# Reordering the start of the first expert layer: first weight load, value-gate products, table switch and PE filler matmuls

A Trainium2 kernel in raw Bass, reviewed for correctness before it was run.

## The reference

~~~python
import numpy as np
import jax
import jax.numpy as jnp
def _softmax(x, axis=-1):
    return jax.nn.softmax(x, axis=axis)
def _gelu(x):
    return jax.nn.gelu(x, approximate=True)
def _silu(x):
    return jax.nn.silu(x)
def _sigmoid(x):
    return jax.nn.sigmoid(x)
def _layernorm(x, axis=-1, eps=1e-05):
    m = jnp.mean(x, axis=axis, keepdims=True)
    v = jnp.var(x, axis=axis, keepdims=True)
    return (x - m) / jnp.sqrt(v + eps)
def _scatter_add(tgt, idx, src, axis=0):
    return tgt.at[idx].add(src)
def _segment_sum(src, seg, n):
    return jax.ops.segment_sum(src, seg, n)
kernel_name = 'mk_flamingo_gated_d2_seqx_r4_7173f2'
def setup_inputs(seed: int=0):
    np.random.seed(seed)
    _w = jnp.asarray
    def _rec_inputs():
        import jax
        import jax.numpy as jnp
        _rk = jax.random.key(seed)
        x = -0.000125 + 0.9999 * jax.random.normal(jax.random.fold_in(_rk, 1), (16, 128, 256), jnp.float32)
        _lenS = 128 - jax.random.randint(jax.random.fold_in(_rk, 7), (16,), 0, max(1, 128 // 4) + 1, jnp.int32)
        _lenS2 = 128 - jax.random.randint(jax.random.fold_in(_rk, 8), (16,), 0, max(1, 128 // 4) + 1, jnp.int32)
        _ctx_1024P = jax.random.normal(jax.random.fold_in(_rk, 11), (16, 16, 256), jnp.float32)
        _ctx_1024c = jax.random.dirichlet(jax.random.fold_in(_rk, 511), 0.3 * jnp.ones((16,), jnp.float32), (16, 128))
        _ctx_1024t = jnp.einsum('bsk,bkd->bsd', _ctx_1024c, _ctx_1024P)
        _ctx_1024t = _ctx_1024t * jax.lax.rsqrt(jnp.mean(jnp.square(_ctx_1024t)) + 1e-12) * 0.953939
        ctx_1024 = -1.52775e-05 + 0.999936 * (_ctx_1024t + 0.3 * jax.random.normal(jax.random.fold_in(_rk, 611), (16, 128, 256), jnp.float32))
        _validS = jnp.arange(128)[None, :] < _lenS[:, None]
        _validS2 = jnp.arange(128)[None, :] < _lenS2[:, None]
        _causal = jnp.tril(jnp.ones((128, 128), dtype=bool))
        mask_Bx1xS2_bk0 = jnp.logical_not(jnp.broadcast_to(_validS2[:, None, :], (16, 1, 128)))
        _g = jax.random.normal(jax.random.fold_in(_rk, 9001), (2, 2), jnp.float32)
        _g = jnp.sign(_g) * jnp.maximum(jnp.abs(_g), 1.0) + (_g == 0) * 1.0
        g_xattn = _g[0]
        g_ffn = _g[1]
        return (x, ctx_1024, mask_Bx1xS2_bk0, g_xattn, g_ffn)
    x, ctx_1024, mask_Bx1xS2_bk0, g_xattn, g_ffn = _rec_inputs()
    def _L0_xattn_setup():
        import jax, jax.numpy as jnp
        import numpy as np
        DECAY = 0.9
        key = jax.random.key(seed)
        k1, k2, k3 = jax.random.split(key, 3)
        B, S, D = (8, 1024, 256)
        q = jax.random.normal(k1, (B, S, D), dtype=jnp.float32)
        k = jax.random.normal(k2, (B, S, D), dtype=jnp.float32)
        v = jax.random.normal(k3, (B, S, D), dtype=jnp.float32)
        return {'q': q, 'k': k, 'v': v}
    _L0_xattn_all = _L0_xattn_setup()
    _L0_xattn_in = {k: v for k, v in _L0_xattn_all.items() if k in ()}
    del _L0_xattn_all
    def _L0_ffn_setup():
        import math
        import jax, jax.numpy as jnp
        import numpy as np
        B, T, H = (4, 512, 256)
        E, K, F = (8, 2, 512)
        CAP_FACTOR = 1.25
        def _moe_forward(x, Wg, W_in, W_out):
            b, t, h = x.shape
            xf = x.reshape(-1, h)
            S = xf.shape[0]
            C = int(math.ceil(K * S / E * CAP_FACTOR))
            logits = xf @ Wg
            probs = jax.nn.softmax(logits, axis=-1)
            top_vals, top_idx = jax.lax.top_k(probs, K)
            flat_idx = top_idx.T.reshape(-1)
            onehot = jax.nn.one_hot(flat_idx, E, dtype=jnp.int32)
            cum = jnp.cumsum(onehot, axis=0) - 1
            loc = jnp.take_along_axis(cum, flat_idx[:, None], axis=1)[:, 0]
            loc = loc.reshape(K, S).T
            keep = loc < C
            gates = top_vals * keep.astype(top_vals.dtype)
            denom = jnp.maximum(gates.sum(-1, keepdims=True), 1e-09)
            gates = gates / denom
            loc_c = jnp.where(keep, loc, C)
            e_flat = top_idx.reshape(-1)
            l_flat = loc_c.reshape(-1)
            xk = jnp.broadcast_to(xf[:, None, :], (S, K, h)).reshape(-1, h)
            xk = jnp.where(keep.reshape(-1, 1), xk, 0.0)
            buf = jnp.zeros((E, C + 1, h), x.dtype).at[e_flat, l_flat].set(xk)
            inp = buf[:, :C]
            hid = jnp.einsum('ech,ehf->ecf', inp, W_in)
            a, g = jnp.split(hid, 2, axis=-1)
            hid = jax.nn.gelu(a, approximate=False) * g
            out_e = jnp.einsum('ecf,efh->ech', hid, W_out)
            out_pad = jnp.concatenate([out_e, jnp.zeros((E, 1, h), out_e.dtype)], axis=1)
            gathered = out_pad[e_flat, l_flat].reshape(S, K, h)
            y = (gathered * gates[..., None]).sum(axis=1)
            return y.reshape(b, t, h)
        key = jax.random.key(seed)
        k1, k2, k3, k4 = jax.random.split(key, 4)
        x = jax.random.normal(k1, (B, T, H), dtype=jnp.float32)
        Wg = jax.random.normal(k2, (H, E), dtype=jnp.float32) * 0.02
        W_in = jax.random.normal(k3, (E, H, 2 * F), dtype=jnp.float32) * (1.0 / math.sqrt(H))
        W_out = jax.random.normal(k4, (E, F, H), dtype=jnp.float32) * (1.0 / math.sqrt(F))
        return {'x': x, 'Wg': Wg, 'W_in': W_in, 'W_out': W_out}
    _L0_ffn_all = _L0_ffn_setup()
    _L0_ffn_in = {k: v for k, v in _L0_ffn_all.items() if k in ('Wg', 'W_in', 'W_out')}
    del _L0_ffn_all
    def _L1_xattn_setup():
        import jax, jax.numpy as jnp
        import numpy as np
        B, S, E, D = (4, 512, 256, 256)
        NEG_INF = float('-inf')
        key = jax.random.key(seed)
        ks = jax.random.split(key, 10)
        query = jax.random.normal(ks[0], (B, S, E), dtype=jnp.float32)
        key_t = jax.random.normal(ks[1], (B, S, E), dtype=jnp.float32)
        value = jax.random.normal(ks[2], (B, S, E), dtype=jnp.float32)
        sc = 1.0 / np.sqrt(E)
        Wq = jax.random.uniform(ks[3], (D, E), jnp.float32, -sc, sc)
        bq = jax.random.uniform(ks[4], (D,), jnp.float32, -sc, sc)
        Wk = jax.random.uniform(ks[5], (D, E), jnp.float32, -sc, sc)
        bk = jax.random.uniform(ks[6], (D,), jnp.float32, -sc, sc)
        Wv = jax.random.uniform(ks[7], (D, E), jnp.float32, -sc, sc)
        bv = jax.random.uniform(ks[8], (D,), jnp.float32, -sc, sc)
        lengths = jax.random.randint(ks[9], (B, 1, 1), 1, S + 1)
        pos = jnp.arange(S)[None, None, :]
        padding_mask = pos >= lengths
        return {'query': query, 'key': key_t, 'value': value, 'Wq': Wq, 'bq': bq, 'Wk': Wk, 'bk': bk, 'Wv': Wv, 'bv': bv, 'padding_mask': padding_mask, 'look_ahead_mask': 1}
    _L1_xattn_all = _L1_xattn_setup()
    _L1_xattn_in = {k: v for k, v in _L1_xattn_all.items() if k in ('Wq', 'bq', 'Wk', 'bk', 'Wv', 'bv')}
    del _L1_xattn_all
    def _L1_ffn_setup():
        import jax, jax.numpy as jnp
        import numpy as np
        K = 2
        key = jax.random.key(seed)
        k1, k2, k3, k4 = jax.random.split(key, 4)
        B, S, D, E, F = (2, 256, 256, 8, 1024)
        x = jax.random.normal(k1, (B, S, D), dtype=jnp.float32)
        gate_w = jax.random.normal(k2, (E, D), dtype=jnp.float32) * (1.0 / np.sqrt(D))
        w1 = jax.random.normal(k3, (E, D, F), dtype=jnp.float32) * (1.0 / np.sqrt(D))
        w2 = jax.random.normal(k4, (E, F, D), dtype=jnp.float32) * (1.0 / np.sqrt(F))
        return {'x': x, 'gate_w': gate_w, 'w1': w1, 'w2': w2}
    _L1_ffn_all = _L1_ffn_setup()
    _L1_ffn_in = {k: v for k, v in _L1_ffn_all.items() if k in ('gate_w', 'w1', 'w2')}
    del _L1_ffn_all
    return {'x': x, 'ctx_1024': ctx_1024, 'mask_Bx1xS2_bk0': mask_Bx1xS2_bk0, 'g_xattn': g_xattn, 'g_ffn': g_ffn, 'L0_ffn_Wg': _L0_ffn_in['Wg'], 'L0_ffn_W_in': _L0_ffn_in['W_in'], 'L0_ffn_W_out': _L0_ffn_in['W_out'], 'L1_xattn_Wq': _L1_xattn_in['Wq'], 'L1_xattn_bq': _L1_xattn_in['bq'], 'L1_xattn_Wk': _L1_xattn_in['Wk'], 'L1_xattn_bk': _L1_xattn_in['bk'], 'L1_xattn_Wv': _L1_xattn_in['Wv'], 'L1_xattn_bv': _L1_xattn_in['bv'], 'L1_ffn_gate_w': _L1_ffn_in['gate_w'], 'L1_ffn_w1': _L1_ffn_in['w1'], 'L1_ffn_w2': _L1_ffn_in['w2']}
def reference(x, ctx_1024, mask_Bx1xS2_bk0, g_xattn, g_ffn, L0_ffn_Wg, L0_ffn_W_in, L0_ffn_W_out, L1_xattn_Wq, L1_xattn_bq, L1_xattn_Wk, L1_xattn_bk, L1_xattn_Wv, L1_xattn_bv, L1_ffn_gate_w, L1_ffn_w1, L1_ffn_w2):
    import jax
    import jax.numpy as jnp
    def _L0_xattn_ref(q, k, v):
        import jax, jax.numpy as jnp
        import numpy as np
        DECAY = 0.9
        kv = jnp.swapaxes(k * v, 0, 1)
        def step(r, kv_t):
            r = DECAY * r + kv_t
            return (r, r)
        r0 = jnp.zeros(q.shape[:1] + q.shape[2:], dtype=q.dtype)
        _, rs = jax.lax.scan(step, r0, kv)
        return q * jnp.swapaxes(rs, 0, 1)
    def _L0_ffn_ref(x, Wg, W_in, W_out):
        import math
        import jax, jax.numpy as jnp
        import numpy as np
        B, T, H = (4, 512, 256)
        E, K, F = (8, 2, 512)
        CAP_FACTOR = 1.25
        def _moe_forward(x, Wg, W_in, W_out):
            b, t, h = x.shape
            xf = x.reshape(-1, h)
            S = xf.shape[0]
            C = int(math.ceil(K * S / E * CAP_FACTOR))
            logits = xf @ Wg
            probs = jax.nn.softmax(logits, axis=-1)
            top_vals, top_idx = jax.lax.top_k(probs, K)
            flat_idx = top_idx.T.reshape(-1)
            onehot = jax.nn.one_hot(flat_idx, E, dtype=jnp.int32)
            cum = jnp.cumsum(onehot, axis=0) - 1
            loc = jnp.take_along_axis(cum, flat_idx[:, None], axis=1)[:, 0]
            loc = loc.reshape(K, S).T
            keep = loc < C
            gates = top_vals * keep.astype(top_vals.dtype)
            denom = jnp.maximum(gates.sum(-1, keepdims=True), 1e-09)
            gates = gates / denom
            loc_c = jnp.where(keep, loc, C)
            e_flat = top_idx.reshape(-1)
            l_flat = loc_c.reshape(-1)
            xk = jnp.broadcast_to(xf[:, None, :], (S, K, h)).reshape(-1, h)
            xk = jnp.where(keep.reshape(-1, 1), xk, 0.0)
            buf = jnp.zeros((E, C + 1, h), x.dtype).at[e_flat, l_flat].set(xk)
            inp = buf[:, :C]
            hid = jnp.einsum('ech,ehf->ecf', inp, W_in)
            a, g = jnp.split(hid, 2, axis=-1)
            hid = jax.nn.gelu(a, approximate=False) * g
            out_e = jnp.einsum('ecf,efh->ech', hid, W_out)
            out_pad = jnp.concatenate([out_e, jnp.zeros((E, 1, h), out_e.dtype)], axis=1)
            gathered = out_pad[e_flat, l_flat].reshape(S, K, h)
            y = (gathered * gates[..., None]).sum(axis=1)
            return y.reshape(b, t, h)
        return _moe_forward(x, Wg, W_in, W_out)
    def _L1_xattn_ref(query, key, value, Wq, bq, Wk, bk, Wv, bv, padding_mask, look_ahead_mask):
        import jax, jax.numpy as jnp
        import numpy as np
        B, S, E, D = (4, 512, 256, 256)
        NEG_INF = float('-inf')
        q = query @ Wq.T + bq
        k = key @ Wk.T + bk
        v = value @ Wv.T + bv
        scale = jnp.sqrt(jnp.asarray(q.shape[-1], q.dtype))
        qk = jnp.einsum('bqd,bkd->bqk', q, k) / scale
        if padding_mask is not None:
            qk = jnp.where(padding_mask, NEG_INF, qk)
        if look_ahead_mask:
            causal = jnp.where(jnp.tril(jnp.ones((q.shape[1], k.shape[1]), dtype=bool)), jnp.asarray(0.0, qk.dtype), jnp.asarray(NEG_INF, qk.dtype))
            qk = qk + causal
        attn = jax.nn.softmax(qk, axis=-1)
        return jnp.einsum('bqk,bkd->bqd', attn, v)
    def _L1_ffn_ref(x, gate_w, w1, w2):
        import jax, jax.numpy as jnp
        import numpy as np
        K = 2
        D = x.shape[-1]
        xt = x.reshape(-1, D)
        T = xt.shape[0]
        E = gate_w.shape[0]
        logits = jnp.einsum('td,ed->te', xt, gate_w)
        w_topk, sel = jax.lax.top_k(logits, K)
        w_topk = jax.nn.softmax(w_topk.astype(jnp.float32), axis=-1).astype(x.dtype)
        combine = jnp.zeros((T, E), dtype=x.dtype)
        combine = combine.at[jnp.arange(T)[:, None], sel].add(w_topk)
        h = jax.nn.silu(jnp.einsum('td,edf->tef', xt, w1))
        y = jnp.einsum('tef,efd->ted', h, w2)
        out = jnp.einsum('ted,te->td', y, combine)
        return out.reshape(x.shape)
    x = x + jnp.tanh(g_xattn[0]) * _L0_xattn_ref(_layernorm(x, axis=-1), ctx_1024, ctx_1024)
    x = x + jnp.tanh(g_ffn[0]) * _L0_ffn_ref(_layernorm(x, axis=-1), L0_ffn_Wg, L0_ffn_W_in, L0_ffn_W_out)
    x = x + jnp.tanh(g_xattn[1]) * _L1_xattn_ref(_layernorm(x, axis=-1), ctx_1024, ctx_1024, L1_xattn_Wq, L1_xattn_bq, L1_xattn_Wk, L1_xattn_bk, L1_xattn_Wv, L1_xattn_bv, mask_Bx1xS2_bk0, 1)
    x = x + jnp.tanh(g_ffn[1]) * _L1_ffn_ref(_layernorm(x, axis=-1), L1_ffn_gate_w, L1_ffn_w1, L1_ffn_w2)
    return x
_drawn_inputs = setup_inputs
def setup_inputs(seed=0):
    import zlib
    import numpy as np
    out = dict(_drawn_inputs(seed))
    spreads = {'g_ffn': (-1.0, 0.6)}
    factors = {'L1_xattn_Wq': 8.0,
     'L1_xattn_bq': 38.606,
     'L1_xattn_Wk': 8.0,
     'L1_xattn_bk': 64.0,
     'L1_xattn_bv': 8.0}
    for name, (base, spread) in spreads.items():
        noise = np.random.default_rng([zlib.crc32(name.encode()), seed]).standard_normal(out[name].shape)
        drawn = base * np.exp(spread * noise) if base else spread * noise
        out[name] = jnp.asarray(drawn.astype(out[name].dtype))
    for name, factor in factors.items():
        out[name] = (out[name] * factor).astype(out[name].dtype)
    return out
~~~

## The kernel before

This version passed the check below.

Parts that the change does not touch are left out, as marked.

~~~python
import math
from contextlib import ExitStack
import numpy as np
import concourse.bass as bass
from concourse import mybir
ALU = mybir.AluOpType
ACT = mybir.ActivationFunctionType
AX = mybir.AxisListType
F32 = mybir.dt.float32
F32R = mybir.dt.float32r
BF16 = mybir.dt.bfloat16
I32 = mybir.dt.int32
U32 = mybir.dt.uint32
U8 = mybir.dt.uint8
P = 128
NB, S, D = 16, 128, 256
T = NB * S
DC = D // P
E, K = 8, 2
QB = 4
NQ = NB // QB
QN = QB * P
NG = K * NB
F0 = 512
F1 = 1024
CAP = math.ceil(K * T / E * 1.25)
CT = CAP // P
TILES0 = E * CT
PAIRS = (CT + 1) // 2
# ... lines 30 to 32 left out
NA = max(TILES0, 2 * PAIRS1)
SLOTS1 = 4
GROUPS = 4
HALF = CAP // 2
FB0 = F0 // P
FB1 = F1 // P
PIECES = 4
STEPS0 = 2 * FB0
DG = D + K
LN_EPS = 1e-5
NEG = -1.0e30
WIN = DC * 2 * F0
WOUT0 = F0 // P * D
WOUT1 = F1 // P * D
SCALE = 1.0 / math.sqrt(D)
# ... lines 48 to 53 left out
CF_W = _at
CB = {"before": (0, P), "ones": (P, 2 * P), "group": (2 * P, 2 * P + NG)}
CB_W = 2 * P + NG
MAP_PARTS = 4
MAP_BLOCKS = 3
def constants():
# ... lines 60 to 67 left out
    put("reset", np.tile(np.arange(NG) > 0, E)[None, :])
# ... lines 69 to 79 left out
def build(nc, x, ctxt, mask, g_xattn, g_ffn, wg0, w_in, w_out, wq, bq, wk, bk, wvT, wv, bvc, bv, wg1T, w1, w2, cf_d, out):
    with ExitStack() as ctx:
        def sb(name, shape, dt=F32):
            return ctx.enter_context(nc.sbuf_tensor(name, shape, dt))
        def sem(name):
            return ctx.enter_context(nc.semaphore(name))
        xn_rows = [nc.dram_tensor(f"xn_rows{layer}", [T, width], F32) for layer, width in ((0, D), (1, DG))]
        y_rows = nc.dram_tensor("y_rows", [K * T + NA * P, D], F32)
# ... lines 88 to 170 left out
        def psum(name):
            return ctx.enter_context(nc.psum_tensor(name, [P, 2, 512], F32))
        PA, PB, PC, PD = psum("PA"), psum("PB"), psum("PC"), psum("PD")
# ... lines 174 to 181 left out
        def wout_half(k):
            return slice(WIN + k * WOUT0 // 2, WIN + (k + 1) * WOUT0 // 2)
        def tiles_of(pair):
            return ((0, 1), (2,), (3, 4))[pair]
        def bank0(pair):
            return PB[:, pair % 2, 0:len(tiles_of(pair)) * D].rearrange("p (t c n) -> p t c n", c=DC, n=P)
        def pair_at(x, pair):
            at = tiles_of(pair)
            return x[:, :, at[0] * P:(at[-1] + 1) * P].rearrange("p c (t n) -> p t c n", n=P)
# ... lines 191 to 262 left out
        def logits_at(q):
            return (PD, PC)[q // 2][:, q % 2, 0:QB * E]
        def vg_at(q):
            return (PA, PD)[q // 2][:, q % 2, 0:QB * E]
        EV2 = {}
# ... lines 268 to 271 left out
        VAR, COEF, XN = {}, {}, {}
# ... lines 273 to 284 left out
        TAB_EXPERT, TAB_SPLIT, TAB_LANDED, TAB_NUMBER = range(4)
# ... lines 286 to 307 left out
        def _(sp):
# ... lines 309 to 319 left out
                        sp.dma_start(wqkv[:, n, :, :], w.rearrange("(c p) d -> p c d", p=P)).then_inc(small_in, 16)
                    for n, b in enumerate((bq, bk, bvc)):
                        sp.dma_start(bqk[:, n, :], b).then_inc(small_in, 16)
                    sp.dma_start(bvb[:, :], bv.partition_broadcast(P)).then_inc(small_in, 16)
                    for n, w in enumerate((wg0, wg1T)):
                        sp.dma_start(wg[:, n, :, 0:E], w.rearrange("(c p) e -> p c e", p=P)).then_inc(small_in, 16)
            sp.dma_start(wv_rows, wv.rearrange("(c p) d -> p c d", p=P)).then_inc(wv_in, 16)
            sp.dma_start(mask8[:, :], mask.rearrange("b o s -> (b o s)").partition_broadcast(P)).then_inc(mask_in, 16)
            def load(layer, wanted, first):
                src, n = ((w_in_v, w_out_v), (w1_v, w2_v))[layer][1 - first], (DC, (FB0, FB1)[layer])[1 - first]
                dst = raw[:, 0:WIN] if first else raw[:, WIN:WIN + (WOUT0, WOUT1)[layer]]
                sp.dma_start(dst.rearrange("p (c f) -> p c f", c=n), src[wanted])\
                    .then_inc((win_in if first else wout_in)[layer], 16)
            load(0, 0, False)
            sp.wait_ge(zero_ready, 1)
            for n in range(K * NQ):
                sp.dma_start(tiles(y_rows, n * QN, QB), ys[:, 0:QB, :]).then_inc(zero_out, 16)
            for q in range(NQ):
                sp.wait_ge(xn_ready, XN[1, q])
                sp.dma_start(tiles(xn_rows[0], q * QN, QB), xn[:, q % 2]).then_inc(xn_out0[q % 2], 16)
            sp.wait_ge(ret_done, NQ)
            load(0, 0, True)
            sp.wait_ge(xt0_done, PAIRS)
            for e in range(1, E):
                for hi, lo, first in ((win_hi[0], win_lo[0], True), (wout_hi[0], wout_lo[0], False)):
                    sp.wait_ge(hi, 2 * e)
                    sp.wait_ge(lo, 2 * e)
                    load(0, e, first)
            def fetch(q):
                for k in range(K):
                    sp.dma_start(yk(q, k), tiles(y_rows, k * T + q * QN, QB)).then_inc(y_in[q], 16)
            for hi, lo, first in ((win_hi[0], win_lo[0], True), (wout_hi[0], wout_lo[0], False)):
                sp.wait_ge(hi, 2 * E)
                sp.wait_ge(lo, 2 * E)
                load(1, 0, first)
            for s in range(2 * CT):
                sp.wait_ge(s0_out[s], 16 * E // 2)
            for q in range(NQ):
                if q >= 2:
                    sp.wait_ge(yk_used, q - 1)
# ... lines 360 to 369 left out
            with sp.Fori(0, PAIRS1) as j:
                changes = sp.value_load(tabi[0:1, TAB_LANDED, bass.ds(j, 1)], min_val=0, max_val=16 * (E + 1))
                with sp.If(changes > 0):
                    e = sp.value_load(tabi[0:1, TAB_EXPERT, bass.ds(j, 1)], min_val=0, max_val=E - 1)
                    need = sp.value_load(tabi[0:1, TAB_SPLIT, bass.ds(j, 1)], min_val=1,
                                         max_val=PIECES * (PAIRS1 + 1))
                    for hi, lo, first in ((win_hi[1], win_lo[1], True), (wout_hi[1], wout_lo[1], False)):
                        sp.wait_ge(hi, need)
                        sp.wait_ge(lo, need)
                        load(1, e, first)
        @block.gpsimd
        def _(pool):
            pool.memset(ys[:, 0:QB, :], 0.0).then_inc(zero_ready, 1)
            for t in range(NQ):
                pool.wait_ge(ctx_in[t], 16)
                if t >= 2:
                    pool.wait_ge(ret_done, t - 1)
                pool.tensor_tensor(cx2[:, t % 2], cx[:, t * QB:(t + 1) * QB, :], cx[:, t * QB:(t + 1) * QB, :],
                                   ALU.mult).then_inc(sq_ready, 1)
                if t == 0:
# ... lines 390 to 392 left out
                    for k in range(DC):
                        pool.tensor_tensor(bv_wide[:, k, :], c("ones"), bqk[:, 2, k:k + 1].broadcast_to([P, P]),
                                           ALU.mult).then_inc(wide_ready, 1)
            def value_bias(n):
                pool.wait_ge(evac_done, EV1["v", n // QB])
                ins = pool.tensor_tensor(vv[:, n, :], vv[:, n, :], bvb[:, :], ALU.add)
                if n % QB == QB - 1:
                    ins.then_inc(v_ready, 1)
# ... lines 401 to 464 left out
            def gate1(p):
                for j in (2 * p, 2 * p + 1):
# ... lines 467 to 471 left out
                    pool.wait_ge(pool_chain, gate_step + j + 1)
                    pool.tensor_tensor(at, at, at_row[:, D:D + 1], ALU.add).then_inc(slot_gate_ready, 1)
                    pool.wait_ge(slot_gate_ready, j + 1)
            def scatter1(p):
                for j in (2 * p, 2 * p + 1):
                    pool.wait_ge(y1_evac, 4 + j + 1)
                    pool.indirect_dma_start(out, bass.IndirectOffsetOnAxis(ap=row_o[:, j:j + 1], axis=0),
                                            ys[:, j % SLOTS1, :], None, compute_op=ALU.add).then_inc(s1_out[j % 2], 16)
            def free1(p):
                for t in range(2):
# ... lines 482 to 507 left out
        def _(act):
# ... lines 509 to 512 left out
            def root(n, q, scale=1.0):
                if (n, q) != (3, NQ - 2):
                    act.wait_ge(var_ready, VAR[n, q] - ((n, q) == (3, NQ - 1)))
                m = place(n, q)
                act.activation(lnv[:, m, :], mv[:, m, :, 1], ACT.Ln, bias=c("eps"), scale=scale).then_inc(ln_ready, 1)
                act.wait_ge(ln_ready, VAR[n, q])
                act.activation(rstd[:, m, :], lnv[:, m, :], ACT.Exp, scale=-0.5).then_inc(sd_ready, 1)
# ... lines 520 to 547 left out
            def value_weights_out():
                act.wait_ge(evac_ready, EV1["wv", 0])
                act.activation(flat(wvg[:, :, :]), wvg_psum, ACT.Copy).then_inc(evac_done, 1)
            def normalise1(q):
                if q >= 2:
# ... lines 553 to 583 left out
            def win0(e, k):
                act.wait_ge(win_in[0], e * 16 + 16)
                act.activation(whi[:, k * 2 * F0:(k + 1) * 2 * F0], raw[:, k * 2 * F0:(k + 1) * 2 * F0], ACT.Copy)\
                    .then_inc(win_hi[0], 1)
            def wout0(e, k):
                act.wait_ge(wout_in[0], e * 16 + 16)
                act.activation(whi[:, wout_half(k)], raw[:, wout_half(k)], ACT.Copy).then_inc(wout_hi[0], 1)
            def xt0(e, pair):
                act.wait_ge(xt0_done, e * PAIRS + pair + 1)
                act.activation(pair_at(xhi, pair), bank0(pair), ACT.Copy).then_inc(xt0_hi, 1)
            def hid0(e, first=False):
                for s in range(STEPS0 + 1):
                    if s == 2:
                        xt0(e, 2)
                    if s < STEPS0:
                        act.wait_ge(hid0_done, e * STEPS0 + s + 1)
                        act.wait_ge(h0_lo, e * STEPS0 + s + 1)
                        act.activation(ga[:, s % 4, :], (PA, PC)[s % 2][:, 0, 0:HALF], ACT.Gelu)\
                            .then_inc(gelu_done, 1)
                    if s >= 1:
                        act.wait_ge(hid0_used, e * STEPS0 + s + 2)
                        act.activation(hid_at(hhi, s - 1), ga[:, (s - 1) % 4, :], ACT.Copy).then_inc(h0_hi, 1)
                    if s in (2, 4) and not first:
                        wout0(e, s // 2 - 1)
            def evac0(par, e, tiles_now):
                for t in tiles_now:
                    act.wait_ge(y0_done, e * CT + t + 1)
                    act.wait_ge(ys0_free, e * CT + t + 1)
                    act.activation(ys[:, par * CT + t, :], PD[:, (par * CT + t) % 2, 0:D], ACT.Copy)\
                        .then_inc(y0_evac, 1)
            def out0(par, e):
                evac0(par, e, [0])
                win0(e + 1, 0)
                xt0(e + 1, 0)
                xt0(e + 1, 1)
                evac0(par, e, [1])
                win0(e + 1, 1)
                evac0(par, e, range(2, CT))
            part_part(0)
            for k in range(DC):
                win0(0, k)
            act.wait_ge(e_arg, 1)
            act.activation(lg[:, :, :], lg[:, :, :], ACT.Exp)
            act.activation(rr[:, 1, :], rr[:, 0, :], ACT.Exp).then_inc(e_ready, 1)
            values_out(1)
            for k in range(2):
                wout0(0, k)
            act.activation(warm[:, 0:1], c("eps"), ACT.Gelu)
            act.sem_inc(y0_evac, 2)
            for pair in range(PAIRS - 1):
                xt0(0, pair)
            hid0(0, first=True)
            out0(0, 0)
            with act.Fori(0, E // 2 - 1) as i:
                for par in (1, 0):
                    e = i * 2 + 2 - par
                    hid0(e)
                    out0(par, e)
            hid0(E - 1)
            evac0(1, E - 1, range(CT))
            context_out(2)
            context_out(3)
            act.preload_act_table_set("natural_log_exp_and_others")
            def split1(arrived, count, done, piece, now=range(PIECES)):
                act.wait_ge(arrived, count)
                for n in now:
                    act.activation(piece(whi, n), piece(raw, n), ACT.Copy).then_inc(done, 1)
            split1(win_in[1], 16, win_hi[1], piece_in)
            def rows_turned(q):
                act.wait_ge(evac2_ready, EV2["xT2", q])
# ... lines 654 to 726 left out
            part_part(1)
            act.activation(warm[:, 1:2], c("eps"), ACT.Silu)
            split1(wout_in[1], 16, wout_hi[1], piece_out)
            def landed(p):
# ... lines 731 to 797 left out
        def _(dve):
# ... lines 799 to 835 left out
            def retained(q):
                dve.wait_ge(xn0_ready, q + 1)
                dve.wait_ge(ret_done, q + 1)
                rows = flat(xn0[q % 2])
                link(dve.scalar_tensor_tensor(rows, rows, tg[:, 0:1], flat(retained_at(q)[:, :, :]), ALU.mult,
                                              ALU.mult))
                dve.sem_inc(ret_used, 1)
            def added(q):
                xq = flat(xs[:, q * QB:(q + 1) * QB, :])
                link(dve.tensor_tensor(xq, xq, flat(xn0[q % 2]), ALU.add))
                dve.sem_inc(x1_ready, 1)
            norm0(0)
            dve.wait_ge(cf_in, 16)
            link(dve.tensor_copy(group_wide[:, :, :], c("group").unsqueeze(2).broadcast_to([P, NG, NA])))
            coefs(0, 0)
            dve.wait_ge(tanh_ready, 1)
# ... lines 852 to 862 left out
            link(dve.tensor_tensor(wg[:, :, :, 0:E], wg[:, :, :, 0:E],
                                   wg_mean[:, :, :].unsqueeze(2).broadcast_to([P, 2, DC, E]), ALU.add))
            dve.sem_inc(wg_ready, 1)
            norm_stats(1, 1)
# ... lines 867 to 883 left out
            def one_hots(layer):
                link(dve.tensor_copy(eidx[:, :].rearrange("p (k b) -> p k b", k=K),
                                     topi[:, :, 0:K].rearrange("p b k -> p k b")))
                link(dve.tensor_tensor(oh[:, :, :], eidx[:, :].unsqueeze(1).broadcast_to([P, E, NG]),
                                       c("iota_e").unsqueeze(2).broadcast_to([P, E, NG]), ALU.is_equal))
                dve.sem_inc(oh_ready, 1)
                link(dve.tensor_tensor_scan(flat(cum[:, :, :]), c("reset"), flat(oh[:, :, :]), 0.0, ALU.mult, ALU.add))
                dve.sem_inc(cum_ready, 1)
            mixed = PD[:, 0, NB * (E + 1):NB * (2 * E + 1)].rearrange("p (b e) -> p b e", e=E)
            rank, totals = PD[:, 1, 0:E * NG], PD[:, 0, 288:288 + E]
            def pick(base=None):
# ... lines 895 to 897 left out
                else:
                    link(dve.tensor_tensor(loc[:, :, :], rank.rearrange("p (e g) -> p e g", e=E),
                                           base.unsqueeze(2).broadcast_to([P, E, NG]), ALU.add))
                    link(dve.tensor_tensor(at, at, flat(oh[:, :, :]), ALU.mult))
                with nc.allow_low_precision(reason="whole numbers below 2**24"):
                    link(dve.tensor_reduce(smi[:, 0, :], loc[:, :, :].rearrange("p e g -> p g e"), AX.X, ALU.add))
                link(dve.tensor_scalar(smi[:, 1, :], smi[:, 0, :], P - 1, None, ALU.bitwise_and))
                link(dve.tensor_scalar(smi[:, 2, :], smi[:, 0, :], 7, None, ALU.arith_shift_right))
            def turned_slots(layer):
                dve.wait_ge(map_done, layer + 1)
                part, group = (PD[:, 0, 128 + n * NA:128 + (n + 1) * NA] for n in range(2))
                link(dve.tensor_copy(inv[:, 0, :], group))
                link(dve.scalar_tensor_tensor(row_y[:, :], inv[:, 0, :], float(P), part, ALU.mult, ALU.add))
                link(dve.tensor_scalar(row_x[:, :], row_y[:, :], T - 1, None, ALU.bitwise_and))
                dve.sem_inc(rows_ready, 1)
            real = PD[:, 0, 128 + 2 * NA:128 + 3 * NA]
            def maps(layer, high_slot):
                dve.tensor_tensor(oha, high_slot.unsqueeze(2).broadcast_to([P, NG, NA]),
                                  c("iota_a").unsqueeze(1).broadcast_to([P, NG, NA]), ALU.is_equal)\
                    .then_inc(oha_ready, 1)
                dve.wait_ge(oha_ready, layer + 1)
                dve.tensor_tensor(by_group, oha, group_wide[:, :, :], ALU.mult)\
                    .then_inc(group_ready, 1)
                for n in range(MAP_PARTS):
                    at = slice(n * NG // MAP_PARTS, (n + 1) * NG // MAP_PARTS)
                    dve.tensor_tensor(ohb[:, at, :], smi[:, 1, at].unsqueeze(2).broadcast_to([P, NG // MAP_PARTS, P]),
                                      c("iota").unsqueeze(1).broadcast_to([P, NG // MAP_PARTS, P]), ALU.is_equal)\
                        .then_inc(map_ready, 1)
            one_hots(0)
            dve.wait_ge(rank_done, 1)
            pick()
            link(dve.tensor_scalar(sm[:, 1, :], smi[:, 0, :], float(CAP), float(64), ALU.is_ge, ALU.mult))
            link(dve.scalar_tensor_tensor(sm[:, 2, :], eidx[:, :], float(CT), smi[:, 2, :], ALU.mult, ALU.add))
            link(dve.tensor_tensor(sm[:, 3, :], sm[:, 1, :], sm[:, 2, :], ALU.add))
            dve.wait_ge(zero_out, 16 * K * NQ)
            maps(0, sm[:, 3, :])
            link(dve.tensor_tensor(lg[:, :, :], lg[:, :, :], top[:, :, 0:1].broadcast_to([P, NB, E]), ALU.subtract))
            of_token = root_of(1)
            link(dve.tensor_tensor(lg[:, :, :], lg[:, :, :], of_token.unsqueeze(2).broadcast_to([P, NB, E]), ALU.mult))
            link(dve.tensor_tensor(rr[:, 0, :], top[:, :, 1], top[:, :, 0], ALU.subtract))
            link(dve.tensor_tensor(rr[:, 0, :], rr[:, 0, :], of_token, ALU.mult))
            dve.sem_inc(e_arg, 1)
            turned_slots(0)
            dve.wait_ge(totals_done, 1)
            link(dve.tensor_scalar(full[:, :], totals, float(CAP - P), None, ALU.is_gt))
            link(dve.tensor_tensor(inv[:, 2, :], row_y[:, :], c("trash"), ALU.subtract))
            link(dve.tensor_tensor(inv[:, 3, :], inv[:, 2, :], real, ALU.mult))
            link(dve.tensor_tensor(row_y[:, :], inv[:, 3, :], c("trash"), ALU.add))
            dve.sem_inc(target0_ready, 1)
            def gates0():
                dve.wait_ge(e_ready, 1)
                link(dve.tensor_reduce(rr[:, 2, :], lg[:, :, :], AX.X, ALU.add))
                link(dve.reciprocal(rr[:, 3, :], rr[:, 2, :]))
                link(dve.tensor_tensor(rr[:, 1, :], rr[:, 1, :], rr[:, 3, :], ALU.mult))
                link(dve.tensor_scalar(sm[:, 4, :], smi[:, 0, :], float(CAP), None, ALU.is_lt))
                for k, p in enumerate((rr[:, 3, :], rr[:, 1, :])):
                    ins = dve.tensor_tensor(sm[:, 5, k * NB:(k + 1) * NB], p, sm[:, 4, k * NB:(k + 1) * NB], ALU.mult)
                link(ins)
                link(dve.tensor_tensor(rr[:, 0, :], sm[:, 5, 0:NB], sm[:, 5, NB:NG], ALU.add))
                link(dve.tensor_scalar(rr[:, 2, :], rr[:, 0, :], 1e-9, None, ALU.max))
                link(dve.reciprocal(rr[:, 3, :], rr[:, 2, :]))
                link(dve.tensor_scalar(rr[:, 3, :], rr[:, 3, :], tg[:, 2:3], None, ALU.mult))
                for k in range(K):
                    ins = dve.tensor_tensor(gates[:, k * NB:(k + 1) * NB], sm[:, 5, k * NB:(k + 1) * NB],
                                            rr[:, 3, :], ALU.mult)
                link(ins)
                dve.sem_inc(gates_ready, 1)
            def value_gates(q):
                dve.wait_ge(vg_done, q + 1)
                link(dve.tensor_tensor(vg[:, q * QB:(q + 1) * QB, :], vg_at(q).rearrange("p (b e) -> p b e", e=E),
                                       wvg[:, DC:DC + 1, :].broadcast_to([P, QB, E]), ALU.add))
                dve.sem_inc(vg_ready, 1)
            def masks():
                dve.tensor_copy(ident16[:, :], ident).then_inc(pad_ready, 1)
                link(dve.tensor_scalar(tg2[:, :], tg[:, 3:4], -2.0, None, ALU.mult))
                dve.wait_ge(mask_in, 16)
                dve.scalar_tensor_tensor(mask_at.rearrange("p (b s) -> p b s", s=S),
                                         mask8[:, :].rearrange("p (b s) -> p b s", s=S), NEG,
                                         c("causal").unsqueeze(1).broadcast_to([P, NB, S]), ALU.mult, ALU.add)\
                    .then_inc(pad_ready, 1)
            def win0(e, k):
                dve.wait_ge(win_hi[0], e * DC + k + 1)
                at = slice(k * 2 * F0, (k + 1) * 2 * F0)
                dve.tensor_tensor(wlo[:, at], raw[:, at], whi[:, at].bitcast(F32), ALU.subtract)\
                    .then_inc(win_lo[0], 1)
            def wout0(e, k):
                dve.wait_ge(wout_hi[0], e * 2 + k + 1)
                at = wout_half(k)
                dve.tensor_tensor(wlo[:, at], raw[:, at], whi[:, at].bitcast(F32), ALU.subtract)\
                    .then_inc(wout_lo[0], 1)
            def xt0(e, pair):
                dve.wait_ge(xt0_hi, e * PAIRS + pair + 1)
                dve.tensor_tensor(pair_at(xlo, pair), bank0(pair), pair_at(xhi, pair).bitcast(F32), ALU.subtract)\
                    .then_inc(xt0_lo, 1)
            def hid0(e, first=False):
                for s in range(STEPS0 + 1):
                    if s == 2:
                        xt0(e, 2)
                    if s < STEPS0:
                        dve.wait_ge(gelu_done, e * STEPS0 + s + 1)
                        dve.tensor_tensor(ga[:, s % 4, :], ga[:, s % 4, :], (PA, PC)[s % 2][:, 1, 0:HALF],
                                          ALU.mult).then_inc(hid0_used, 1)
                    if s >= 1:
                        dve.wait_ge(h0_hi, e * STEPS0 + s)
                        dve.tensor_tensor(hid_at(hlo, s - 1), ga[:, (s - 1) % 4, :],
                                          hid_at(hhi, s - 1).bitcast(F32), ALU.subtract).then_inc(h0_lo, 1)
                    if s in (3, 5) and not first:
                        wout0(e, s // 2 - 1)
            def out0(e):
                win0(e + 1, 0)
                xt0(e + 1, 0)
                xt0(e + 1, 1)
                win0(e + 1, 1)
            dve.sem_inc(h0_lo, 4)
            dve.sem_inc(ys0_free, 2 * CT)
            for k in range(DC):
                win0(0, k)
            gates0()
            xt0(0, 0)
            value_gates(0)
            value_gates(1)
            dve.sem_inc(hid0_used, 2)
            xt0(0, 1)
            for k in range(2):
                wout0(0, k)
            hid0(0, first=True)
            out0(0)
            with dve.Fori(0, E - 2) as i:
                hid0(i + 1)
                out0(i + 1)
            hid0(E - 1)
            def low(dst, src, hi):
                return dve.tensor_tensor(dst, src, hi.bitcast(F32), ALU.subtract)
            def split1(before_it, hi_done, done, piece, now=range(PIECES)):
                for n in now:
                    dve.wait_ge(hi_done, before_it + n + 1)
                    low(piece(wlo, n), piece(raw, n), piece(whi, n)).then_inc(done, 1)
            def combine(q):
                dve.wait_ge(y_in[q], 32)
                for k in range(K):
                    for b in range(QB - 1 if q else QB):
                        n = q * QB + b
                        ins = dve.scalar_tensor_tensor(xs[:, n, :], yk(q, k)[:, b, :],
                                                       gates[:, k * NB + n:k * NB + n + 1], xs[:, n, :],
                                                       ALU.mult, ALU.add)
                    link(ins)
                if q:
                    dve.wait_ge(share_done, q)
            masks()
            split1(0, win_hi[1], win_lo[1], piece_in)
            value_gates(2)
            def values_joined(q):
                dve.wait_ge(evac_ready, EV1["v", q])
                dve.tensor_tensor(vv[:, q * QB:(q + 1) * QB, :],
                                  flat(values_at(q)[:, :, :]).rearrange("p (b d) -> p b d", b=QB),
                                  bvb[:, :].unsqueeze(1).broadcast_to([P, QB, D]), ALU.add).then_inc(v_ready, 1)
            def mixed_logits(q):
                dve.wait_ge(lg_done, NQ + q + 1)
                dve.wait_ge(root2_ready, q + 1)
                quad = slice(q * QB, (q + 1) * QB)
                link(dve.tensor_tensor(lg[:, quad, :], logits[:, quad, 0:E],
                                       sd[:, place(2, q), :].unsqueeze(2).broadcast_to([P, QB, E]), ALU.mult))
                link(dve.tensor_tensor(part_lg[:, :, :], mixed[:, quad, :],
                                       att[:, q % 2, 3, :].unsqueeze(2).broadcast_to([P, QB, E]), ALU.mult))
                dve.sem_inc(lg_used, 1)
                link(dve.tensor_tensor(lg[:, quad, :], lg[:, quad, :], part_lg[:, :, :], ALU.add))
            def attended(q):
                dve.wait_ge(pv_done, q + 1)
                for b in range(QB):
                    xb = xs[:, q * QB + b, :]
                    ins = dve.scalar_tensor_tensor(xb, PC[:, b // 2, (b % 2) * D:(b % 2 + 1) * D],
                                                   att[:, q % 2, 3, b:b + 1], xb, ALU.mult, ALU.add)
                link(ins)
                dve.sem_inc(pv_used, 1)
            def row_terms(q):
                dve.wait_ge(a_done, q + 1)
                link(dve.tensor_scalar(att[:, q % 2, 4, :], logits[:, q * QB:(q + 1) * QB, E], row_term[:, 0:1], None,
                                       ALU.add))
                dve.sem_inc(row_read, 1)
            def highest(q):
                dve.wait_ge(sc_done, q + 1)
                of = att[:, q % 2]
                link(dve.tensor_reduce(of[:, 0, :], scores_at(q).rearrange("p (b s) -> p b s", b=QB), AX.X, ALU.max))
                link(dve.scalar_tensor_tensor(of[:, 5, :], of[:, 0, :], SCALE, of[:, 4, :], ALU.mult, ALU.add))
                link(dve.scalar_tensor_tensor(of[:, 1, :], of[:, 5, :], -1.0, of[:, 4, :], ALU.mult, ALU.add))
                dve.sem_inc(sc_ready, 1)
            def shares(q):
# ... lines 1085 to 1093 left out
            joined(0)
            value_gates(3)
            values_joined(2)
            coefs(2, 0)
# ... lines 1098 to 1243 left out
        def _(pe):
# ... lines 1245 to 1253 left out
            def router(layer, q):
                pe.wait_ge(wg_ready, 1)
                if layer == 1:
                    pe.wait_ge(lg_used, NQ + max(q - 1, 0))
                    pe.wait_ge(vg_ready, NQ - 1)
                    pe.wait_ge(row_read, q)
                src = xT if layer else rows_at(q)
# ... lines 1261 to 1266 left out
            pe.wait_ge(cf_in, 16)
            def busy(count, at=PC):
                if at is PA:
                    pe.wait_ge(ret_used, NQ - 1)
                for n in range(count):
                    pe.matmul(at[:, 0, 0:P], ident, decay, start=True, stop=True)
            def retention(q):
                pe.wait_ge(sq_ready, q + 1)
# ... lines 1275 to 1278 left out
                for n in range(2):
                    mm = pe.matmul(retained_at(q)[:, n, :], decay, flat(cx2[:, q % 2, 2 * n:2 * n + 2, :]), start=True, stop=True)
                mm.then_inc(ret_done, 1)
            def router_sums():
                product(wg_sum, [c("ones")] * DC, [wg[:, :, k, 0:E] for k in range(DC)]).then_inc(evac_ready, 1)
# ... lines 1284 to 1325 left out
            def rows_router(q):
# ... lines 1327 to 1329 left out
                router(0, q)
            def value_gates(q, tiles_now=range(QB)):
                pe.wait_ge(evac_done, max(EV1["cT", q], EV1["wv", 0]))
                if q >= 2:
                    pe.wait_ge(y0_evac, 2 + E * CT)
                cT = context_at(q)
                for b in tiles_now:
                    mm = product(vg_at(q)[:, b * E:(b + 1) * E], [cT[:, k, b * P:(b + 1) * P] for k in range(DC)],
                                 [wvg[:, k, :] for k in range(DC)])
                if QB - 1 in tiles_now:
                    mm.then_inc(vg_done, 1)
            retention(0)
            context(0)
            busy(4)
            values(0)
            retention(1)
            rows(0)
            router_sums()
            weights(0)
            retention(2)
            weights(1)
            rows(1)
            retention(3)
            rows_router(0)
            busy(5, PA)
            rows(2)
            rows_router(1)
            busy(11, PA)
            rows(3)
            rows_router(2)
            rows_router(3)
            value_weights()
            value_gates(0, [0, 1, 2])
            def ranks(layer):
                pe.wait_ge(oh_ready, layer + 1)
                pe.matmul(PD[:, 1, 0:E * NG], before, flat(oh[:, :, :]), start=True, stop=False)
                pe.wait_ge(cum_ready, layer + 1)
                pe.matmul(PD[:, 0, 288:288 + E], ones_b, cum[:, :, NG - 1], start=True, stop=True)\
                    .then_inc(totals_done, 1)
                pe.matmul(PD[:, 1, 0:E * NG], ones_b, flat(cum[:, :, :]), start=False, stop=True).then_inc(rank_done, 1)
            def invert(layer):
                for ready in (part_ready, group_ready):
                    pe.wait_ge(ready, layer + 1)
                for g in range(NG):
                    if g % (NG // MAP_PARTS) == 0:
                        pe.wait_ge(map_ready, layer * MAP_PARTS + g // (NG // MAP_PARTS) + 1)
                    mm = pe.matmul(PD[:, 0, 128:128 + MAP_BLOCKS * NA], ohb[:, g, :], rhs_a[:, g, :], start=(g == 0),
                                   stop=(g == NG - 1))
                mm.then_inc(map_done, 1)
            pe.wait_ge(cb_ready, 1)
            ranks(0)
            context(1)
            value_gates(0, [3])
            invert(0)
            values(1)
            value_gates(1)
            pe.wait_ge(evac_done, EV1["v", 1])
            def exact(dst, lhs_hi, lhs_lo, rhs_hi, rhs_lo, first=True, last=True):
                n = len(lhs_hi)
                for k in range(n):
                    for a, b in ((lhs_hi, rhs_hi), (lhs_hi, rhs_lo), (lhs_lo, rhs_hi)):
                        mm = pe.matmul(dst, a[k], b[k], start=(first and k == 0 and a is lhs_hi and b is rhs_hi),
                                       stop=(last and k == n - 1 and a is lhs_lo))
                return mm
            def xt0(i, par, e, pair, filler=0):
                if pair == 2:
                    pe.wait_ge(xt0_lo, e * PAIRS + 1)
                for t in tiles_of(pair):
                    s = par * CT + t
                    pe.wait_ge(g0_in[s], i * 16 + 16)
                    for k in range(DC):
                        mm = pe.transpose(bank0(pair)[:, t - tiles_of(pair)[0], k, :], xg[:, s, k * P:(k + 1) * P], ident)
                    if t == tiles_of(pair)[-1]:
                        mm.then_inc(xt0_done, 1)
                    busy(filler)
            def hid0(i, par, e, width, steps_now):
                for s in steps_now:
# ... lines 1407 to 1409 left out
                    pe.wait_ge(xt0_lo, e * PAIRS + PAIRS - 1 + half)
                    pe.wait_ge(hid0_used, e * STEPS0 + s + 1)
                    for n in range(2):
                        col = n * F0 + fb * P
# ... lines 1414 to 1421 left out
            def out0(par, e, width, tiles_now):
                for t in tiles_now:
# ... lines 1424 to 1433 left out
                    else:
                        pe.matmul(bank, hhi[:, 0:P], whi[:, WIN:WIN + D], start=True, stop=True).then_inc(y0_done, 1)
            def expert0(i, par, e):
                wide = pe.value_load(full[0:1, bass.ds(e, 1)], min_val=0, max_val=1)
# ... lines 1438 to 1456 left out
            with pe.Fori(0, E // 2) as i:
                for par in range(2):
                    expert0(i, par, i * 2 + par)
            pe.wait_ge(hid0_used, E * STEPS0 + 2)
            context(2)
            context(3)
            value_gates(2)
            value_gates(3)
            values(2)
            values(3)
            for n in range(16):
                pe.matmul(PA[:, 0, 0:P], ident, decay, start=True, stop=True)
            def rows_turned(t):
                pe.wait_ge(xn_ready, XN[2, t])
# ... lines 1471 to 1488 left out
            def scores(t):
                pe.wait_ge(pad_ready, 2)
                if t == 1:
                    pe.wait_ge(vg_ready, NQ)
                if t >= 2:
                    pe.wait_ge(exp_done, t - 1)
# ... lines 1495 to 1597 left out
def kernel(**inputs):
# ... lines 1599 to 1602 left out
    def give(name, a):
        a = np.ascontiguousarray(a)
        arrays[name] = a
        args.append(nc.dram_tensor(name, a.shape, mybir.dt.from_np(a.dtype), kind="ExternalInput").ap())
# ... lines 1607 to 1621 left out
    out = nc.dram_tensor("out", (T + 2 * P, D), F32, kind="ExternalOutput").ap()
# ... lines 1623 to 1626 left out
~~~

## The change

The change shortens the stretch between the layer-0 router and the first expert. The first `w_in` load is issued before the last quarter of normalised rows is stored. The rank matmuls no longer queue behind the value-gate products, and the value-gate additions on the vector engine move into times when it would wait anyway. The Gelu table is loaded before the value evacuation, the `w_out` splits alternate with the first transposes, and `busy(6)` and `busy(9)` keep the PE array active while it waits.

~~~diff
--- before.py
+++ after.py
@@ -334,12 +334,13 @@
             sp.wait_ge(zero_ready, 1)
             for n in range(K * NQ):
                 sp.dma_start(tiles(y_rows, n * QN, QB), ys[:, 0:QB, :]).then_inc(zero_out, 16)
             for q in range(NQ):
+                if q == NQ - 1:
+                    sp.wait_ge(ret_done, NQ)
+                    load(0, 0, True)
                 sp.wait_ge(xn_ready, XN[1, q])
                 sp.dma_start(tiles(xn_rows[0], q * QN, QB), xn[:, q % 2]).then_inc(xn_out0[q % 2], 16)
-            sp.wait_ge(ret_done, NQ)
-            load(0, 0, True)
             sp.wait_ge(xt0_done, PAIRS)
             for e in range(1, E):
                 for hi, lo, first in ((win_hi[0], win_lo[0], True), (wout_hi[0], wout_lo[0], False)):
                     sp.wait_ge(hi, 2 * e)
@@ -624,15 +625,14 @@
                 win0(0, k)
             act.wait_ge(e_arg, 1)
             act.activation(lg[:, :, :], lg[:, :, :], ACT.Exp)
             act.activation(rr[:, 1, :], rr[:, 0, :], ACT.Exp).then_inc(e_ready, 1)
+            act.activation(warm[:, 0:1], c("eps"), ACT.Gelu)
             values_out(1)
-            for k in range(2):
-                wout0(0, k)
-            act.activation(warm[:, 0:1], c("eps"), ACT.Gelu)
             act.sem_inc(y0_evac, 2)
             for pair in range(PAIRS - 1):
                 xt0(0, pair)
+                wout0(0, pair)
             hid0(0, first=True)
             out0(0, 0)
             with act.Fori(0, E // 2 - 1) as i:
                 for par in (1, 0):
@@ -922,8 +922,13 @@
                     at = slice(n * NG // MAP_PARTS, (n + 1) * NG // MAP_PARTS)
                     dve.tensor_tensor(ohb[:, at, :], smi[:, 1, at].unsqueeze(2).broadcast_to([P, NG // MAP_PARTS, P]),
                                       c("iota").unsqueeze(1).broadcast_to([P, NG // MAP_PARTS, P]), ALU.is_equal)\
                         .then_inc(map_ready, 1)
+            def value_gates(q):
+                dve.wait_ge(vg_done, q + 1)
+                link(dve.tensor_tensor(vg[:, q * QB:(q + 1) * QB, :], vg_at(q).rearrange("p (b e) -> p b e", e=E),
+                                       wvg[:, DC:DC + 1, :].broadcast_to([P, QB, E]), ALU.add))
+                dve.sem_inc(vg_ready, 1)
             one_hots(0)
             dve.wait_ge(rank_done, 1)
             pick()
             link(dve.tensor_scalar(sm[:, 1, :], smi[:, 0, :], float(CAP), float(64), ALU.is_ge, ALU.mult))
@@ -936,8 +941,9 @@
             link(dve.tensor_tensor(lg[:, :, :], lg[:, :, :], of_token.unsqueeze(2).broadcast_to([P, NB, E]), ALU.mult))
             link(dve.tensor_tensor(rr[:, 0, :], top[:, :, 1], top[:, :, 0], ALU.subtract))
             link(dve.tensor_tensor(rr[:, 0, :], rr[:, 0, :], of_token, ALU.mult))
             dve.sem_inc(e_arg, 1)
+            value_gates(0)
             turned_slots(0)
             dve.wait_ge(totals_done, 1)
             link(dve.tensor_scalar(full[:, :], totals, float(CAP - P), None, ALU.is_gt))
             link(dve.tensor_tensor(inv[:, 2, :], row_y[:, :], c("trash"), ALU.subtract))
@@ -961,13 +967,8 @@
                     ins = dve.tensor_tensor(gates[:, k * NB:(k + 1) * NB], sm[:, 5, k * NB:(k + 1) * NB],
                                             rr[:, 3, :], ALU.mult)
                 link(ins)
                 dve.sem_inc(gates_ready, 1)
-            def value_gates(q):
-                dve.wait_ge(vg_done, q + 1)
-                link(dve.tensor_tensor(vg[:, q * QB:(q + 1) * QB, :], vg_at(q).rearrange("p (b e) -> p b e", e=E),
-                                       wvg[:, DC:DC + 1, :].broadcast_to([P, QB, E]), ALU.add))
-                dve.sem_inc(vg_ready, 1)
             def masks():
                 dve.tensor_copy(ident16[:, :], ident).then_inc(pad_ready, 1)
                 link(dve.tensor_scalar(tg2[:, :], tg[:, 3:4], -2.0, None, ALU.mult))
                 dve.wait_ge(mask_in, 16)
@@ -1011,13 +1012,12 @@
             dve.sem_inc(h0_lo, 4)
             dve.sem_inc(ys0_free, 2 * CT)
             for k in range(DC):
                 win0(0, k)
+            value_gates(1)
+            dve.sem_inc(hid0_used, 2)
             gates0()
             xt0(0, 0)
-            value_gates(0)
-            value_gates(1)
-            dve.sem_inc(hid0_used, 2)
             xt0(0, 1)
             for k in range(2):
                 wout0(0, k)
             hid0(0, first=True)
@@ -1358,9 +1358,9 @@
             rows(3)
             rows_router(2)
             rows_router(3)
             value_weights()
-            value_gates(0, [0, 1, 2])
+            busy(6)
             def ranks(layer):
                 pe.wait_ge(oh_ready, layer + 1)
                 pe.matmul(PD[:, 1, 0:E * NG], before, flat(oh[:, :, :]), start=True, stop=False)
                 pe.wait_ge(cum_ready, layer + 1)
@@ -1377,13 +1377,14 @@
                                    stop=(g == NG - 1))
                 mm.then_inc(map_done, 1)
             pe.wait_ge(cb_ready, 1)
             ranks(0)
+            value_gates(0)
             context(1)
-            value_gates(0, [3])
+            busy(9)
             invert(0)
+            value_gates(1)
             values(1)
-            value_gates(1)
             pe.wait_ge(evac_done, EV1["v", 1])
             def exact(dst, lhs_hi, lhs_lo, rhs_hi, rhs_lo, first=True, last=True):
                 n = len(lhs_hi)
                 for k in range(n):
~~~

## The check

The check is the build for the chip, then a run in the instruction-level simulator with its race detector on. The run must end, and the outputs must be finite and agree with the reference within bounds. The ways it can end:

A. it passes
B. a data race: two accesses to the same memory (SBUF, PSUM or DRAM) that nothing orders, a PSUM bank conflict among them
C. a semaphore race: a wait that different increments can meet, or an increment or clear that is not ordered with a wait and can change what the wait sees
D. deadlock or hang: instructions wait on each other for ever, whether the build finds the cycle, the simulator stops, or the run times out
E. NaN or inf turns up in an output or on the way
F. wrong values: finite, but they differ from the reference by more than the check allows
G. a read of memory that was never written or still holds another tile's data, or an access out of bounds
H. the build refuses the kernel: no space, an operand or instruction that the hardware rules do not allow, or a check of the builder such as low-precision accumulation
I. the chip stops the program with an error

## The review, before the run

**PSUM around the new filler (highest risk).** `busy(count, at=PC)` writes `PC[:, 0, 0:P]`, and its only wait is for `at is PA`. `logits_at(q)` is `(PD, PC)[q // 2][:, q % 2, 0:QB * E]`, so the layer-0 logits of quarter 2 sit in `PC[:, 0, 0:32]`.

The PE order is now `rows_router(2)`, `rows_router(3)`, `value_weights()`, `busy(6)`, and only then `ranks(0)` with its wait on `oh_ready`. That wait is the first visible one that proves the logits were consumed. `busy(6)` comes before it and overwrites the 32 columns. Even at disjoint columns it would share the bank with the reader; the Trainium skill's PSUM page treats two engines on one bank and quadrant as a collision.

Only a hidden wait in `rows_router(3)` or `value_weights()` on the logits' reader would close this. Their evident inputs (`wg`, `wv_rows`, `bv_wide`, transposed rows) do not need one. The two earlier fillers after `rows_router(0)` were `busy(5, PA)` and `busy(11, PA)`, which stay off PC. This line deserves the least trust.

**A wait that disappeared.** Previously `value_gates(0, [0, 1, 2])` made PE wait for `evac_done >= EV1["wv", 0]` before `ranks(0)`. Now `busy(6)` and `ranks(0)` can run while ACT still reads `wvg_psum`. If that view lies in PC bank 0 or in either PD bank that `ranks` writes, this is a second race. Its place is not shown.

**`busy(9)` after `context(1)`.** The logits are consumed by then, through `oh_ready`. It is safe if `context(1)` does not land in PC. `context(0); busy(4)` follows the same pattern and passed, but the bank may alternate. PA is excluded for `context(1)`, because the old order kept partial value gates in PA across it.

**Earlier load.** `load(0, 0, True)` used to follow the wait for `XN[1, 3]`; now it follows `XN[1, 2]` and `ret_done >= NQ`. `cx2` holds 2·4·256 = 2048 words, exactly `WIN`, so `ret_done` looks like the intended guard for an alias. Had `xn0` shared this range, the guard would be too weak, since `added(3)` comes later. SP cannot block here: `retention(3)` needs nothing from the last row store.

**Value gates, checked.**
- `vg_at(0)` and `vg_at(1)` are PA banks 0 and 1. PE next writes PA in `hid0`, which waits for `hid0_used >= 1`. The increment by 2 still follows both DVE reads.
- `values(1)` after `value_gates(1)` is safe unless it writes PA. The old order had already placed `vg_at(0)` in PA before `values(1)`.
- `vg_done` and `vg_ready` keep the order 0, 1. `wvg` reaches DVE through `evac_done`, PE and `vg_done`.

**Deadlock, checked.** DVE `value_gates(0)` needs PE `value_gates(0)`, which needs the `wv` evacuation. The old PE order already required that evacuation before `ranks(0)`, so it comes before ACT's `part_part(0)`. `maps(0)` is issued before DVE waits, so `invert(0)` can proceed. `value_gates(1)` needs the `cT` 1 evacuation, which `values(1)` evidently needed as well.

**ACT order, checked.** `PAIRS - 1` is 2, so the joined loop still performs two `xt0` and two `wout0`. DVE waits for `xt0_hi` 1 and 2, then `wout_hi` 1 and 2, and no cycle results. `values_out(1)` still precedes the `w_out` split and still follows `invert(0)`. Copy works under the Gelu table: the skill's ScalarE page lists it as filler in every set. `y0_evac` still starts with 2.

**Numerics and build.** The formulas, shapes and dtypes are unchanged. Moving `def value_gates` up puts it before its first use. `busy` results are discarded.

The arithmetic would survive the change. The open matter is unordered PSUM access, chiefly `busy(6)` against the readers of `logits_at(2)`.

A 0.32, B 0.55, C 0.02, D 0.04, E 0.01, F 0.04, G 0.01, H 0.005, I 0.005

Forecast: B

## The result

The version failed with a data race.

~~~text
PsumBankConflict: PSUM bank conflict (core 0): DVE READ(PC) and the earlier PE WRITE(PC) both use PSUM bank 4, partitions 0-31, and nothing orders them: the earlier instruction is PE instruction #136 and engine DVE is only synchronized with PE instructions through #116. Two engines may not access one 2048-byte PSUM bank within the same 32-partition quadrant at the same time, reads included and whether or not their bytes overlap (here partitions 0-127 on PE and 0-127 on DVE): the bank is one single-ported RAM per partition and the hardware does not arbitrate. On trn2 the NEFF runs to completion and NRT reports TRAINIUM_NC_ERROR_TYPE_PSUM_COLLISION (NRT_EXEC_COMPLETED_WITH_ERR, code 1004), a colliding read can return corrupted data and a colliding Activation or DVE write is mostly dropped; measured for every pairing of a PE write, an Activation read or write and a DVE read or write in one block, clean across quadrants and across banks. Order the two with a semaphore wait, or put them on different banks. (neuron-cc's scheduler fences such pairs, in a pass concourse does not run; Tile serializes the accesses to each PSUM bank.)
Prior Instruction I-4726 :  PE Matmult out=[dt.float32@PC_set:[[1024, 128], [1, 128]]] in=[dt.float32@cf_set+128:[[1204, 128], [1, 128]], dt.float32@cf_set:[[1204, 128], [1, 128]]] start_tensor_calc=True stop_tensor_calc=True tile_size=(128, 128) tile_position=(0, 0) 
Current Instruction I-3020 : DVE TensorCopy wait:S[lg_done]>=3 out=[dt.float32@lg_set+64:[[128, 128], [1, 32]]] in=[dt.float32@PC_set:[[1024, 128], [1, 32]]]  update:S[dve_chain]++1
~~~

## The repair

A later version passed the same check. Against the failing version:

~~~diff
--- before.py
+++ after.py
@@ -1353,19 +1353,19 @@
             rows_router(0)
             busy(5, PA)
             rows(2)
             rows_router(1)
             busy(11, PA)
             rows(3)
             rows_router(2)
             rows_router(3)
             value_weights()
-            busy(6)
+            busy(6, PB)
             def ranks(layer):
                 pe.wait_ge(oh_ready, layer + 1)
                 pe.matmul(PD[:, 1, 0:E * NG], before, flat(oh[:, :, :]), start=True, stop=False)
                 pe.wait_ge(cum_ready, layer + 1)
                 pe.matmul(PD[:, 0, 288:288 + E], ones_b, cum[:, :, NG - 1], start=True, stop=True)\
                     .then_inc(totals_done, 1)
                 pe.matmul(PD[:, 1, 0:E * NG], ones_b, flat(cum[:, :, :]), start=False, stop=True).then_inc(rank_done, 1)
             def invert(layer):
                 for ready in (part_ready, group_ready):
~~~

## Why

The cause is the new filler line `busy(6)`, placed on the PE queue after `value_weights()` and before `ranks(0)`.

`busy(count, at=PC)` issues `pe.matmul(at[:, 0, 0:P], ident, decay, start=True, stop=True)`. Without a second argument it writes `PC[:, 0, 0:P]`. Its only wait is under `if at is PA`, so on PC it waits for nothing.

That bank still holds live data. `logits_at(q)` is `(PD, PC)[q // 2][:, q % 2, 0:QB * E]`, so quarter 2 of the layer-0 logits occupies `PC[:, 0, 0:32]`. The tensors PA, PB, PC and PD are each `[P, 2, 512]` in F32, two banks apiece. In that order PC starts at bank 4, the bank in the message.

The two instructions named match this:
- The DVE `TensorCopy` waits for `S[lg_done]>=3` and reads 32 columns of PC at offset 0. It writes `lg_set+64`. With E = 8, offset 64 is tile 8, the first tile of quarter 2.
- The PE `Matmult` writes 128 columns of PC and takes both inputs from `cf_set`, 128 columns each. That is the form of a `busy` matmul.

Four visible `busy` calls can write PC, and code order singles out one:
- `busy(4)` comes before `rows_router(2)`. The copy's `lg_done` wait covers it.
- `busy(9)` comes after `ranks(0)`, whose `pe.wait_ge(oh_ready, layer + 1)` puts it behind the DVE one-hot work that consumes the logits. The `busy(filler)` in `xt0`, whose default count is 0, is defined after the call `ranks(0)`, so any call of it comes later too.
- Of these, only `busy(6)` lies after the third `lg_done` increment and before the `oh_ready` wait.

"DVE is only synchronized with PE instructions through #116" fits the end of quarter 2's router products. #136 lies beyond it. DVE's wait proves that the logits were written. Nothing makes PE wait until they have been read.

In the version before, this place held `value_gates(0, [0, 1, 2])`, which writes `vg_at(0)`, PA bank 0. The next visible PE instructions were the `cb_ready` wait and then the `oh_ready` wait in `ranks(0)`.

The columns overlap as well as the bank. `start=True` overwrites, and the tool lists the PE write as the earlier access. In that order the copy would pick up filler products in place of logits, so this is also an overwrite of live data.

The repair changes one line, `busy(6)` to `busy(6, PB)`. The filler then writes PB bank 0, and no early PE write reaches the unread logits. This is a cure: the conflicting access is gone. It adds no wait, so the filler can still run while DVE finishes the router. PB's other users at that moment are not all visible, but the repaired version passed with the race detector on.

Everything else in the change stays in the passing version: the earlier `load(0, 0, True)`, the reordered Gelu table switch and `w_out` splits, the moved value gates and `busy(9)`. None of them had to be undone for the check to pass.

The run does not settle whether `busy(6, PA)` would also have passed. An `oh_ready` wait before the filler would remove the race too (not run), but the filler could then no longer cover that wait.

## On a chip

It can do harm: the Trainium skill's PSUM page says a PE write and a DVE read on one bank and quadrant at once raise `PSUM_COLLISION` (status 1004) and mostly corrupt the read. If the filler lands wholly before the copy there is no collision, but the code shows it overwriting the 32 logit columns, so quarter 2 would be routed on filler values. If the copy finishes first, neither happens, but nothing in the program ensures that order.

## The review in hindsight

The review chose the right letter and named the exact place. The deciding step was to resolve `logits_at(2)` to `PC[:, 0, 0:32]`, set it beside the default target of `busy`, and note that `busy` waits only for PA. It then looked for the first PE wait that proves consumption, found `oh_ready` in `ranks(0)`, and saw that `busy(6)` stands before it.

One sentence is loose. "The arithmetic would survive the change" holds for the formulas, but it sits badly with the review's own remark that `busy(6)` "overwrites the 32 columns". An overwrite of logits before they are read changes values, and the tool lists the write as the earlier access.

The other open suspicions were the wait lost before `ranks(0)` on `wvg_psum`, the bank of `context(1)` beside `busy(9)`, and the earlier first load. The repaired version keeps all of them unchanged and passed, so the check found no fault in them. They depended on lines left out, and the review marked them as open.

## What to carry to other kernels

A filler matmul whose result is thrown away is still a PSUM write. When one is added or moved, list what its target bank holds at that point and find the wait, earlier on the PE queue, that proves the last reader has finished. A producer's semaphore orders only the reader after the writer; the next writer of the same bank and quadrant needs an order of its own, or another bank or quadrant that has been checked in the same way. Check default arguments too: here the helper's default bank and its one conditional wait hid the dependence.
